# A change to a kernel

A Trainium2 kernel in raw Bass. Each change is traced through the code before it is run; then its result is given, and at the end why.

## The inputs

The reference program's inputs, by name, type and shape:

~~~text
x: float32 [3125, 256]
src: int32 [50000]
dst: int32 [50000]
edge_attr_32: float32 [50000, 32]
L0_gnn_W_down: float32 [64, 256]
L0_gnn_b_down: float32 [64]
L0_gnn_W_time: float32 [64, 32]
L0_gnn_b_time: float32 [64]
L0_gnn_W_fusion: float32 [64, 128]
L0_gnn_b_fusion: float32 [64]
L0_gnn_W_up: float32 [256, 64]
L0_gnn_b_up: float32 [256]
L0_ffn_router_w: float32 [32, 256]
L0_ffn_router_b: float32 [32]
L0_ffn_W1: float32 [32, 256, 64]
L0_ffn_b1: float32 [32, 64]
L0_ffn_W2: float32 [32, 64, 256]
L0_ffn_b2: float32 [32, 256]
~~~

## The kernel

This version passes the check below. Parts that the changes do not touch are left out, as marked.

~~~python
from contextlib import ExitStack
import numpy as np
import concourse.bass as bass
from concourse import mybir
P = 128
NODES, CH, EDGES, ED = 3125, 256, 50000, 32
AD = 64
EXPERTS = 32
NB = -(-NODES // P)
CHUNKS, PAIRS, BATCH = 7, 4, 7
CT = PAIRS * 2 * BATCH
ET = CHUNKS * CT
GRP, GRPS = 4, 5
PIECE = GRPS * GRP
ST = PAIRS * PIECE
assert ET * P >= EDGES and ST >= CT + NB - 1 and ST <= P
ROW = AD + 2
PER_BANK, SLOT = 7, 72
BANK = 512
XT = NB + EXPERTS - 1
PRE = 5
NG = NB // PRE
PRE_HALVES = range(0, 2), range(2, PRE)
assert NB % PRE == 0
UP = AD + EXPERTS + 1
RING = 8
TROW = CH + 2
NO_NODE = NB * P - 1
assert NO_NODE >= NODES
EPS = 1e-5
f32, bf16, i32, u32 = mybir.dt.float32, mybir.dt.bfloat16, mybir.dt.int32, mybir.dt.uint32
ALU, ACT = mybir.AluOpType, mybir.ActivationFunctionType
AXX = mybir.AxisListType.X
ds = bass.ds
class Count:
    def __init__(self, eng, sem):
        self.eng, self.sem, self.n = eng, sem, 0
    def after(self, ins):
        ins.then_inc(self.sem, 1)
        self.n = self.n + 1
        self.eng.wait_ge(self.sem, self.n)
    def loop(self, i, start, stop, steps, body):
        n0 = self.n
        self.n = n0 + (i - start) * steps
        base = self.n
        body(i)
        self.n = n0 + (stop - start) * steps
def program(nc, x, src, attr_3, attr_1, wd_t, bd, wt_t, bt, wf_t, bf, wu_t, bu, wu_b, rw_t, rb, w1, b1, w2, b2, out):
    ctx = ExitStack()
    with ctx:
        def sb(name, shape, dt=f32):
            return ctx.enter_context(nc.sbuf_tensor(name, shape, dt))
        def sem(name):
            return ctx.enter_context(nc.semaphore(name))
        edges_sorted = nc.dram_tensor("edges_sorted", (CHUNKS * P * ST, ROW), f32, kind="Internal").ap()
        tokens = nc.dram_tensor("tokens", (NB * P, TROW), f32, kind="Internal").ap()
        table = sb("table", [1, CHUNKS + 1, P], i32)
        ident = sb("ident", [P, P])
        ones = sb("ones", [P, P])
        before = sb("before", [P, P])
# ... lines 61 to 80 left out
        pos_h = sb("pos_h", [P, CT], i32)
        pos_l = sb("pos_l", [P, CT], i32)
        cend = sb("cend", [P, EXPERTS + 1])
        cnt = sb("cnt", [P, EXPERTS])
        nt_i = sb("nt_i", [P, EXPERTS], i32)
        nt = sb("nt", [P, EXPERTS])
        tend = sb("tend", [P, EXPERTS])
        base = sb("base", [P, EXPERTS])
        le = sb("le", [P, EXPERTS])
        off = sb("off", [P, 1])
        attr_sb = sb("attr_sb", [3 * ED + 1, 2, 3 * P])
        ring = sb("ring", [P, 2, BATCH * ROW])
        idx_ring = sb("idx_ring", [P, 2, BATCH], u32)
        edges_sb = sb("edges_sb", [P, 2, PIECE * ROW])
        node_oh = sb("node_oh", [P, GRPS, GRP * P])
        bt_sb = sb("bt_sb", [1, AD])
        wd_sb = sb("wd_sb", [P, 2, AD + EXPERTS])
        bd_sb = sb("bd_sb", [AD, 1])
        wt_sb = sb("wt_sb", [3 * ED + 1, 3 * AD])
        wf_sb = sb("wf_sb", [P, AD])
        bf_sb = sb("bf_sb", [AD, 1])
        wu_sb = sb("wu_sb", [UP, CH + 2 * EXPERTS])
        wub_sb = sb("wub_sb", [P, 2, UP])
        rw_sb = sb("rw_sb", [P, 2, EXPERTS])
        rwc = wd_sb[:, :, AD:AD + EXPERTS]
        rb_sb = sb("rb_sb", [P, EXPERTS])
        b1_sb = sb("b1_sb", [P, EXPERTS * AD])
        w1_sb = sb("w1_sb", [P, EXPERTS * 2 * AD])
        w2_sb = sb("w2_sb", [AD + 1, EXPERTS * CH])
        token = sb("token", [P, NB, TROW])
        xs = token[:, :, 0:CH]
        nrm = sb("nrm", [P, PRE, CH])
        tmean = sb("tmean", [P, NB * AD])
        combT = sb("combT", [P, NB * P])
        mean5 = sb("mean5", [P, PRE, 2 * AD])
        stats = sb("stats", [P, PRE, 6])
        mv5 = sb("mv5", [P, PRE, 2])
        mv = sb("mv", [P, NB, 2])
        rstd = sb("rstd", [P, NB])
        gain = sb("gain", [P, NB])
        rcount = sb("rcount", [P, NB])
        xT = sb("xT", [P, 3, 2 * P])
        lgT_all = sb("lgT_all", [P, NB * P])
        lgT = lgT_all[0:AD + EXPERTS, :]
        fT = sb("fT", [UP, PRE * P])
        hT = sb("hT", [AD + 1, 2 * P])
        parts = sb("parts", [P, NB, 2 * EXPERTS])
        logits_sb = parts[:, :, EXPERTS:2 * EXPERTS]
        top = sb("top", [P, NB])
        from_last = sb("from_last", [P, EXPERTS])
        hid = sb("hid", [P, 2, AD])
        tok_in = sb("tok_in", [P, RING, TROW])
        place_oh = combT[:, 0:NB * P // 2].bitcast(bf16)
        tok_res = combT[:, 0:RING * CH].rearrange("p (r c) -> p r c", r=RING)
        lefts = lgT_all[:, 0:NB * XT].bitcast(bf16).rearrange("p (b k t) -> p b k t", b=NB, k=2)
        perm = sb("perm", [P, XT], u32)
        perm_f = sb("perm_f", [P, XT])
        sums = ctx.enter_context(nc.psum_tensor("sums", [P, 4 * BANK], f32))
        tfp = ctx.enter_context(nc.psum_tensor("tfp", [P, 2 * BANK], f32))
        trp = ctx.enter_context(nc.psum_tensor("trp", [P, BANK], f32))
        mmp = ctx.enter_context(nc.psum_tensor("mmp", [P, BANK], f32))
        banks = [sums[:, k * BANK:(k + 1) * BANK] for k in range(4)]
        tf_p = [tfp[:, h * BANK:(h + 1) * BANK] for h in range(2)]
        HALF = PRE * P // 2
        fused_p = [mmp[0:AD, 0:HALF], trp[0:AD, 0:HALF]]
        up_p = [banks[r % 4][:, 0:CH + 2 * EXPERTS] for r in range(PRE)]
        rw_sum, wur_p = banks[2][:, 0:EXPERTS], banks[3][0:UP, 0:EXPERTS]
        perm_p = trp[:, 0:2 * XT]
        nf_p = banks[0][0:AD + EXPERTS, 0:P]
        tok_p = [b[:, 0:2 * P] for b in tf_p]
        hid_p = [b[:, 0:AD] for b in (mmp, trp)]
        hT_p = [b[0:AD, 0:P] for b in banks[2:4]]
# ... lines 153 to 155 left out
        consts = sem("consts")
        ones_set = sem("ones_set")
        src_in, x_in, gw_in, mw_in, late_in = sem("src_in"), sem("x_in"), sem("gw_in"), sem("mw_in"), sem("late_in")
        cleared = sem("cleared")
# ... lines 160 to 171 left out
        tr_done, tr_copied, nf_done, nf_ready = sem("tr_done"), sem("tr_copied"), sem("nf_done"), sem("nf_ready")
        mean_ready, mt_done, mt_copied, fu_done, fu_ready, up_done, x1_ready = (
            sem("mean_ready"), sem("mt_done"), sem("mt_copied"), sem("fu_done"), sem("fu_ready"), sem("up_done"), sem("x1_ready"))
        tok_built, tok_normed, tok_out = sem("tok_built"), sem("tok_normed"), sem("tok_out")
        rw_summed, rwc_ready, wur_done, wur_ready = sem("rw_summed"), sem("rwc_ready"), sem("wur_done"), sem("wur_ready")
# ... lines 177 to 183 left out
        started = {f: 1 for f in (*ring_ready, tr_copied, nf_ready, tr_done, fu_ready, x1_ready, up_done,
                                  mt_done, lg_kept, lg_ready)}
        started |= {f: 2 for f in oh_used}
        def settled(eng):
            eng.sem_inc(passed[eng.engine], 1)
        passed = {eng.engine: sem(f"passed_{name}") for name, eng in
                  (("dve", nc.vector), ("pool", nc.gpsimd), ("pe", nc.tensor))}
        def expert_steps(eng, step, group=None, after=3):
            def steps(t, n=RING):
                for r in range(n):
                    if r % 4 == 0:
                        values = (group(t + r),) if group else ()
                    step(t + r, r, *values)
            steps(0)
            steps(RING)
            with eng.Fori(2, XT // RING) as m:
                steps(m * RING)
            steps(XT, after)
        LATE = 4 + 4 * 3
        block = ctx.enter_context(nc.Block())
        @block.sync
        def _(sp):
            sp.dma_start(src_i[:, :], src.rearrange("(p t) -> p t", p=P)).then_inc(src_in, 16)
            def clear(c, i):
                dst = edges_sorted[:, :].rearrange("(c p j) f -> c p (j f)", c=CHUNKS, p=P)
                sp.dma_start(dst[ds(c, 1), :, i * PIECE * ROW:(i + 1) * PIECE * ROW].rearrange("o p n -> (o p) n"),
                             empty_row[:, :]).then_inc(cleared, 16)
            def attributes(q, first=False):
                for h in range(2):
                    if not first:
                        sp.wait_ge(tf_done[h], q)
                    sp.dma_start(attr_sb[0:3 * ED, h, 0:2 * P], attr_3[:, ds((2 * q + h) * 2 * P, 2 * P)]).then_inc(attr_in[h], 16)
                    sp.dma_start(attr_sb[0:ED, h, 2 * P:3 * P], attr_1[:, ds((2 * q + h) * P, P)]).then_inc(attr_in[h], 16)
            def load_piece(c, i):
                if i == 0:
                    for h in range(2):
                        sp.wait_ge(scattered[h], BATCH * 16 * PAIRS * (c + 1))
                sp.wait_ge(oh_used[-1], 1 + PAIRS * c + i)
                sp.dma_start(edges_sb[:, i % 2, :], edges_sorted[:, :].rearrange("(c p j) f -> c p (j f)", c=CHUNKS, p=P)
                             [ds(c, 1), :, i * PIECE * ROW:(i + 1) * PIECE * ROW].rearrange("o p n -> (o p) n")
                             ).then_inc(edges_in[i % 2], 16)
# ... lines 225 to 254 left out
            def stage(s, ahead=None, first=False, last=False):
                for i in range(PAIRS):
                    if i == PAIRS - 1 and not last or i < PAIRS - 1 and not first:
                        attributes(PAIRS * s + i + 1)
                    if ahead:
                        ahead(s, i)
                    if i == 0:
                        load_piece(s - 1, 0)
                        load_piece(s - 1, 1)
                    elif i < PAIRS - 1:
                        load_piece(s - 1, i + 1)
            def clear_next(s, i):
                if i == 0:
                    sp.wait_ge(cleared, 16 * PAIRS * (s + 2))
                clear(s + 2, i)
            def share(s, i):
                clear_next(s, i)
                if i == 0:
                    n = EXPERTS // 4 * 2 * AD
                    sp.dma_start(w1_sb[:, ds((s - 1) * n, n)], w1[:, ds((s - 1) * n, n)]).then_inc(late_in, 16)
                elif i == 1:
                    n = EXPERTS // 4 * CH
                    sp.dma_start(w2_sb[0:AD, ds((s - 1) * n, n)], w2[:, ds((s - 1) * n, n)]).then_inc(late_in, 16)
                    sp.dma_start(w2_sb[AD:AD + 1, ds((s - 1) * n, n)], b2[:, ds((s - 1) * n, n)]).then_inc(late_in, 16)
            stage(1, share, first=True)
            with sp.Fori(2, CHUNKS - 2) as s:
                stage(s, share)
            stage(CHUNKS - 2)
            stage(CHUNKS - 1, last=True)
            for i in range(PAIRS):
                load_piece(CHUNKS - 1, i)
            with sp.Fori(0, NG) as g:
                sp.wait_ge(tok_built, 2 * (g + 1))
                sp.wait_ge(x1_ready, 1 + PRE * (g + 1))
# ... lines 289 to 291 left out
        def _(pool):
# ... lines 293 to 299 left out
            pool.iota(part_i[:, :], pattern=[[1, 1]], base=0, channel_multiplier=1).then_inc(consts, 1)
            pool.memset(ident[:, :], 0.0).then_inc(pool_step, 1)
            pool.memset(before[:, :], 0.0).then_inc(pool_step, 1)
            pool.wait_ge(pool_step, 4)
            pool.affine_select(out=before[:, :], in_=before[:, :], compare_op=ALU.is_ge, fill=1.0,
                               base=0, pattern=[[-1, P]], channel_multiplier=1).then_inc(consts, 1)
            pool.affine_select(out=ident[:, :], in_=ident[:, :], compare_op=ALU.not_equal, fill=1.0,
                               base=0, pattern=[[-1, P]], channel_multiplier=1).then_inc(consts, 1)
            with pool.Fori(0, CHUNKS) as s:
                pool.wait_ge(cleared, 16 * PAIRS * (s + 1))
                settled(pool)
                with pool.Fori(0, PAIRS) as i:
                    for h in range(2):
                        pool.wait_ge(ring_ready[h], 1 + 3 * (PAIRS * s + i + 1))
# ... lines 314 to 318 left out
            pool.wait_ge(perm_ready, 1)
            pool.wait_ge(tok_out, 16 * NG)
            def gather(t):
                pool.indirect_dma_start(tok_in[:, t % RING, :], None, tokens[:, :],
                                        bass.IndirectOffsetOnAxis(ap=perm[:, t:t + 1], axis=0)).then_inc(tok_loaded[t % RING], 16)
# ... lines 324 to 335 left out
        def _(act):
            def batches(q, first=False, between=lambda h: None):
                for h in range(2):
                    act.wait_ge(tf_done[h], q + 1)
                    if not first:
                        act.wait_ge(scattered[h], BATCH * 16 * q)
                    r = ring[:, h, :].rearrange("p (j f) -> p j f", f=ROW)
                    act.activation(r[:, :, 0:AD], tfp[:, h * BANK:h * BANK + BATCH * AD].rearrange("p (j f) -> p j f", f=AD),
                                   ACT.Relu).then_inc(ring_ready[h], 1)
                    act.activation(r[:, :, ROW - 1], lo[:, ds((2 * q + h) * BATCH, BATCH)], ACT.Copy).then_inc(ring_ready[h], 1)
                    act.activation(idx_ring[:, h, :], rows_i[:, ds((2 * q + h) * BATCH, BATCH)], ACT.Copy
                                   ).then_inc(ring_ready[h], 1)
                    between(h)
            def stdev(ready, blocks):
                act.wait_ge(var_ready, ready)
                act.activation(rstd[:, blocks], mv[:, blocks, 1], ACT.Sqrt, bias=epsb[:, 0:1]).then_inc(std_ready, 1)
            def stdev_x1(g):
                stdev(NG + g + 1, ds(g * PRE, PRE))
            act.wait_ge(ones_set, 1)
            act.wait_ge(rows_ready, 1)
            def prepare_group(g):
                def norm(r):
                    act.wait_ge(tr_done, 1 + g * PRE + r + 1)
                    act.activation(xT[:, r % 3, :], trp[:, 0:2 * P], ACT.Copy).then_inc(tr_copied, 1)
                def features(r):
                    b = g * PRE + r
                    act.wait_ge(nf_done, b + 1)
                    act.activation(combT[0:AD, ds(b * P, P)], nf_p[0:AD, :], ACT.Relu, bias=bd_sb[:, 0:1]).then_inc(nf_ready, 1)
                    act.activation(lgT[AD:AD + EXPERTS, ds(b * P, P)], nf_p[AD:AD + EXPERTS, :], ACT.Copy).then_inc(lg_kept, 1)
                def half(h):
                    if h == 0:
                        norm(0)
                    for r in PRE_HALVES[h]:
                        if r + 1 < PRE:
                            norm(r + 1)
                        features(r)
                return half
            batches(0, first=True)
            batches(1)
            stdev(NG, slice(0, NB))
            act.wait_ge(mw_in, 16 * 6)
            with act.Fori(2, PAIRS) as i:
                batches(i, between=prepare_group(i - 2))
            act.wait_ge(rows_ready, 2)
            batches(PAIRS, between=prepare_group(2))
            batches(PAIRS + 1, between=prepare_group(3))
            batches(PAIRS + 2, between=prepare_group(4))
            batches(PAIRS + 3)
            act.wait_ge(rows_ready, 3)
            batches(2 * PAIRS)
            with act.Fori(2, CHUNKS - 1) as s:
                with act.Fori(0, PAIRS - 1) as i:
                    batches(PAIRS * s + i + 1)
                act.wait_ge(rows_ready, s + 2)
                batches(PAIRS * (s + 1))
            with act.Fori(PAIRS * (CHUNKS - 1) + 1, PAIRS * CHUNKS) as q:
                batches(q)
            act.wait_ge(late_in, 16 * LATE)
            act.wait_ge(lg_kept, 1 + NB)
            def means_transposed(g):
                act.wait_ge(mt_done, 1 + g + 1)
                act.activation(combT[AD:P, ds(g * PRE * P, 4 * P)], tf_p[0][AD:P, :], ACT.Copy).then_inc(mt_copied, 1)
                act.activation(combT[AD:P, ds((g * PRE + 4) * P, P)], tf_p[1][AD:P, 0:P], ACT.Copy).then_inc(mt_copied, 1)
            def fused(g):
                act.wait_ge(fu_done, g + 1)
                act.wait_ge(up_done, 1 + PRE * g)
                act.activation(fT[AD:AD + EXPERTS, :], lgT[AD:AD + EXPERTS, ds(g * (PRE * P), PRE * P)], ACT.Copy).then_inc(fu_ready, 1)
                for k, half in enumerate(fused_p):
                    act.activation(fT[0:AD, k * HALF:(k + 1) * HALF], half, ACT.Relu, bias=bf_sb[:, 0:1]).then_inc(fu_ready, 1)
            means_transposed(0)
            fused(0)
            means_transposed(1)
            with act.Fori(1, NG - 1) as g:
                fused(g)
                means_transposed(g + 1)
                stdev_x1(g - 1)
            fused(NG - 1)
            stdev_x1(NG - 2)
            stdev_x1(NG - 1)
            def step(t, r):
                h = r % 2
                if not (isinstance(t, int) and t >= XT):
                    act.wait_ge(tok_tr, t + 1)
                    if not (isinstance(t, int) and t < 2):
                        act.wait_ge(hid_done, t - 1)
                    act.activation(xT[:, h, :], tok_p[h], ACT.Copy).then_inc(tok_trc, 1)
                j = t - 2
                if not (isinstance(t, int) and (j < 0 or j >= XT)):
                    act.wait_ge(ht_done, j + 1)
                    if not (isinstance(t, int) and j < 2):
                        act.wait_ge(o_done, j - 1)
                    act.activation(hT[0:AD, h * P:(h + 1) * P], hT_p[h], ACT.Relu).then_inc(ht_ready, 1)
            expert_steps(act, step)
        @block.vector
        def _(dve):
            st = Count(dve, dve_step)
            V = nc.vector
            dve.wait_ge(consts, 3)
            V.memset(wt_sb[:, :], 0.0).then_inc(wt_zero, 1)
            V.memset(wu_sb[:, :], 0.0).then_inc(wu_zero, 1)
            V.memset(ones[:, :], 1.0).then_inc(dve_step, 1)
            V.memset(attr_sb[3 * ED:3 * ED + 1, :, :], 1.0).then_inc(dve_step, 1)
            V.memset(ring[:, :, :].rearrange("p h (j f) -> p h j f", f=ROW)[:, :, :, AD], 1.0).then_inc(dve_step, 1)
            V.memset(hT[AD:AD + 1, :], 1.0).then_inc(dve_step, 1)
            V.memset(epsb[:, :], EPS).then_inc(dve_step, 1)
            V.memset(cend[:, 0:1], 0.0).then_inc(dve_step, 1)
            V.memset(slot_w[:, :], float(SLOT)).then_inc(dve_step, 1)
            V.tensor_copy(iota[:, :], iota_i[:, :]).then_inc(dve_step, 1)
            V.tensor_copy(part[:, :], part_i[:, :]).then_inc(dve_step, 1)
            st.n = 9
            dve.wait_ge(dve_step, st.n)
            V.memset(slot_w[:, PER_BANK - 1:NB:PER_BANK], float(BANK - (PER_BANK - 1) * SLOT)).then_inc(ones_set, 1)
            dve.wait_ge(ones_set, 1)
            V.memset(mean5[:, :, :], 0.0).then_inc(ones_set, 1)
            V.memset(fT[UP - 1:UP, :], 1.0).then_inc(ones_set, 1)
            V.tensor_scalar(blocks_left[:, :], iota[:, 0:NB], -1.0, float(NB - 1), ALU.mult, ALU.add).then_inc(ones_set, 1)
            V.tensor_scalar(parts_left[:, :], part[:, :], -1.0, float(P - 1), ALU.mult, ALU.add).then_inc(ones_set, 1)
            V.tensor_scalar(from_last[:, :], iota[:, 0:EXPERTS], -1.0, float(EXPERTS), ALU.mult, ALU.add).then_inc(ones_set, 1)
            dve.wait_ge(src_in, 16)
            st.after(V.tensor_scalar(tmp_i[:, :], src_i[:, :], 7, None, ALU.logical_shift_right))
            st.after(V.tensor_copy(blk[:, :], tmp_i[:, :]))
            st.after(V.tensor_scalar(tmp_i[:, :], src_i[:, :], P - 1, None, ALU.bitwise_and))
            st.after(V.tensor_copy(lo[:, :], tmp_i[:, :]))
            flat = lambda a: a.rearrange("p b t -> p (b t)")
            def ranking(key, n, w, c, row_of, weight, last, table_out):
                oh = flat(onehot[:, :, :])[:, 0:w * n].rearrange("p (b t) -> p b t", t=n)
                cu = flat(cum[:, :, :])[:, 0:w * n].rearrange("p (b t) -> p b t", t=n)
                def count():
                    st.after(V.tensor_tensor(oh, key.rearrange("p (o t) -> p o t", o=1).to_broadcast([P, w, n]),
                                             iota[:, 0:w].rearrange("p (b o) -> p b o", o=1).to_broadcast([P, w, n]),
                                             ALU.is_equal))
                    st.after(V.tensor_tensor_scan(flat(cu), ones[:, 0:1].to_broadcast([P, w * n]), flat(oh), 0.0,
                                                  ALU.mult, ALU.add))
                    st.after(V.tensor_copy(cend[:, 1:w + 1], cu[:, :, n - 1]))
                    V.tensor_tensor(cnt[:, 0:w], cend[:, 1:w + 1], cend[:, 0:w], ALU.subtract).then_inc(cnt_ready, 1)
                def place():
                    dve.wait_ge(cnt_sum, c + 1)
                    st.after(V.tensor_scalar(nt_i[:, 0:w], total_p[:, 0:w], float(P - 1), None, ALU.add))
                    st.after(V.tensor_scalar(nt_i[:, 0:w], nt_i[:, 0:w], 7, None, ALU.logical_shift_right))
                    st.after(V.tensor_copy(nt[:, 0:w], nt_i[:, 0:w]))
                    st.after(V.tensor_tensor_scan(tend[:, 0:w], ones[:, 0:1].to_broadcast([P, w]), nt[:, 0:w], 0.0,
                                                  ALU.mult, ALU.add))
                    st.after(V.tensor_tensor(base[:, 0:w], tend[:, 0:w], nt[:, 0:w], ALU.subtract))
                    st.after(V.scalar_tensor_tensor(base[:, 0:w], base[:, 0:w], float(P), before_p[:, 0:w], ALU.mult, ALU.add))
                    st.after(V.scalar_tensor_tensor(base[:, 0:w], base[:, 0:w], -1.0, cend[:, 0:w], ALU.add, ALU.subtract))
                    st.after(V.tensor_scalar(le[:, 0:w], tend[:, 0:w], part[:, 0:1], None, ALU.is_le))
                    st.after(V.tensor_tensor(le[:, 0:w], le[:, 0:w], weight, ALU.mult))
                    V.reduce_sum(off[:, :], le[:, 0:w], axis=AXX).then_inc(off_ready, 1)
                    st.after(V.tensor_tensor(cu, cu, base[:, 0:w].rearrange("p (b o) -> p b o", o=1).to_broadcast([P, w, n]),
                                             ALU.add))
                    st.after(V.tensor_tensor(cu, cu, oh, ALU.mult))
                    st.after(V.reduce_sum(pos[:, 0:n], cu.rearrange("p b t -> p t b"), axis=AXX))
                    row_of()
                def tabulate():
                    dve.wait_ge(off_row, c + 1)
                    V.tensor_scalar(table_out, table_p, last, None, ALU.min).then_inc(table_ready, 1)
                return count, place, tabulate
            def rank_edges(c):
                def rows():
                    st.after(V.tensor_copy(pos_i[:, :], pos[:, 0:CT]))
                    st.after(V.tensor_scalar(pos_h[:, :], pos_i[:, :], 7, None, ALU.logical_shift_right))
                    st.after(V.tensor_scalar(pos_l[:, :], pos_i[:, :], P - 1, None, ALU.bitwise_and))
                    st.after(V.tensor_scalar(pos_l[:, :], pos_l[:, :], float(ST), None, ALU.mult))
                    st.after(V.tensor_tensor(pos[:, 0:CT], pos_l[:, :], pos_h[:, :], ALU.add))
                    V.tensor_tensor(rows_i[:, ds(c * CT, CT)], pos[:, 0:CT], chunk_base[:, ds(c, 1)].to_broadcast([P, CT]),
                                    ALU.add).then_inc(rows_ready, 1)
                return ranking(blk[:, ds(c * CT, CT)], CT, NB, c, rows, slot_w[:, :], float(4 * BANK),
                               table[0:1, ds(c, 1), :].rearrange("a o t -> a (o t)"))
            st.after(V.tensor_scalar(chunk_base[:, :], iota[:, 0:CHUNKS], float(P * ST), None, ALU.mult))
            n0 = st.n
            for part_of_it in rank_edges(0):
# ... lines 507 to 511 left out
            for k in range(2):
                V.scalar_tensor_tensor(rwc[:, k, :], rw_sum, -1.0 / CH, rw_sb[:, k, :], ALU.mult, ALU.add).then_inc(rwc_ready, 1)
            dve.wait_ge(x_in, 16)
            def block_stats(b, r):
                settled(dve)
                V.bn_stats(stats[:, r, :], xs[:, ds(b, 1), :].rearrange("p o c -> p (o c)")).then_inc(dve_step, 1)
            def group_stats(g):
                st.n = st.n + PRE
                dve.wait_ge(dve_step, st.n)
                settled(dve)
                for r in range(PRE):
                    V.bn_aggr(mv5[:, r, :], stats[:, r, :]).then_inc(dve_step, 1)
                st.n = st.n + PRE
                dve.wait_ge(dve_step, st.n)
                V.tensor_copy(mv[:, ds(PRE * g, PRE), :], mv5[:, :, :]).then_inc(var_ready, 1)
            with dve.Fori(0, NG) as g:
                def all_stats(g):
                    for r in range(PRE):
                        block_stats(PRE * g + r, r)
                    group_stats(g)
                st.loop(g, 0, NG, 2 * PRE, all_stats)
            dve.wait_ge(std_ready, 1)
            st.after(V.tensor_scalar(gain[:, :], rstd[:, :], 1.0, None, ALU.add))
# ... lines 535 to 537 left out
            V.tensor_copy(wu_sb[:, CH:CH + EXPERTS], wur_p).then_inc(wur_ready, 1)
            V.tensor_copy(wu_sb[AD:AD + EXPERTS, CH + EXPERTS:CH + 2 * EXPERTS], ident[AD:AD + EXPERTS, AD:AD + EXPERTS]
                          ).then_inc(wur_ready, 1)
            def normed(to, b, ready):
                xb = xs[:, ds(b, 1), :].rearrange("p o c -> p (o c)")
                V.tensor_scalar(to, xb, mv[:, ds(b, 1), 0], rstd[:, ds(b, 1)], ALU.subtract, ALU.mult).then_inc(ready, 1)
                return xb
            with dve.Fori(0, NG) as g:
                def norm(g):
                    dve.wait_ge(tr_done, 1 + PRE * g)
                    for r in range(PRE):
                        normed(nrm[:, r, :], PRE * g + r, xn_ready)
                    dve.wait_ge(xn_ready, PRE * g + PRE)
                    group = xs[:, ds(PRE * g, PRE), :]
                    st.after(V.tensor_tensor(group, group, nrm[:, :, :], ALU.add))
                st.loop(g, 0, NG, 1, norm)
            for part_of_it in rank_edges(2):
                part_of_it()
            def node_onehots(c, i):
                n = PAIRS * c + i
                dve.wait_ge(edges_in[i % 2], 16 * (PAIRS // 2 * c + i // 2 + 1))
                for r in range(GRPS):
                    dve.wait_ge(oh_used[r], 2 + n)
                    rows = edges_sb[:, i % 2, r * GRP * ROW:(r + 1) * GRP * ROW].rearrange("p (j f) -> p j f", f=ROW)
                    V.tensor_tensor(node_oh[:, r, :].rearrange("p (j n) -> p j n", n=P),
                                    rows[:, :, ROW - 1:ROW].to_broadcast([P, GRP, P]),
                                    iota[:, :].rearrange("p (o n) -> p o n", o=1).to_broadcast([P, GRP, P]),
                                    ALU.is_equal).then_inc(oh_ready[r], 1)
            with dve.Fori(1, CHUNKS - 2) as s:
                def mid(s):
                    parts = rank_edges(s + 2)
                    for i in range(PAIRS):
                        node_onehots(s - 1, i)
                        if i < len(parts):
                            parts[i]()
                st.loop(s, 1, CHUNKS - 2, steps, mid)
            for c in range(CHUNKS - 3, CHUNKS):
                for i in range(PAIRS):
                    node_onehots(c, i)
            for r in range(GRPS):
                dve.wait_ge(oh_used[r], 2 + PAIRS * CHUNKS)
            dve.wait_ge(nf_ready, 1 + NB)
            for k in range(4):
                a, z = k * PER_BANK, min(NB, (k + 1) * PER_BANK)
                sl = slots[:, k, 0:(z - a) * SLOT].rearrange("p (b f) -> p b f", f=SLOT)
                st.after(V.tensor_scalar(rcount[:, a:z], sl[:, :, AD], 1.0, None, ALU.max))
            st.after(V.reciprocal(rcount[:, :], rcount[:, :]))
            for k in range(4):
                a, z = k * PER_BANK, min(NB, (k + 1) * PER_BANK)
                sl = slots[:, k, 0:(z - a) * SLOT].rearrange("p (b f) -> p b f", f=SLOT)
                st.after(V.tensor_tensor(tmean[:, a * AD:z * AD].rearrange("p (b f) -> p b f", f=AD), sl[:, :, 0:AD],
                                         rcount[:, a:z].rearrange("p (b o) -> p b o", o=1).to_broadcast([P, z - a, AD]),
                                         ALU.mult))
            def means(g):
                dve.wait_ge(mt_done, 1 + g)
                V.tensor_copy(mean5[:, :, AD:2 * AD], tmean[:, ds(g * PRE * AD, PRE * AD)].rearrange("p (b f) -> p b f", f=AD)
                              ).then_inc(mean_ready, 1)
            def add_group(g):
                for r in range(PRE):
                    b = PRE * g + r
                    xb = xs[:, ds(b, 1), :].rearrange("p o c -> p (o c)")
                    dve.wait_ge(up_done, 1 + b + 1)
                    lg = parts[:, ds(b, 1), :].rearrange("p o e -> p (o e)")
                    V.tensor_tensor(xb, xb, up_p[r][:, 0:CH], ALU.add).then_inc(x1_ready, 1)
                    V.tensor_copy(lg, up_p[r][:, CH:CH + 2 * EXPERTS]).then_inc(lg_ready, 1)
                    dve.wait_ge(x1_ready, 1 + b + 1)
                    block_stats(b, r)
                group_stats(g)
            def route_group(g):
                blocks = ds(PRE * g, PRE)
                lg = parts[:, blocks, EXPERTS:2 * EXPERTS]
                by_block = lambda a: a[:, blocks].rearrange("p (b o) -> p b o", o=1).to_broadcast([P, PRE, EXPERTS])
                by_expert = lambda a: a[:, :].rearrange("p (o e) -> p o e", o=1).to_broadcast([P, PRE, EXPERTS])
                dve.wait_ge(std_ready, 1 + g + 1)
                st.after(V.reciprocal(rstd[:, blocks], rstd[:, blocks]))
                V.tensor_copy(token[:, blocks, CH:CH + 1], mv[:, blocks, 0:1]).then_inc(tok_built, 1)
                V.tensor_copy(token[:, blocks, CH + 1:CH + 2], rstd[:, blocks].rearrange("p (b o) -> p b o", o=1)
                              ).then_inc(tok_built, 1)
                dve.wait_ge(lg_ready, 1 + PRE * (g + 1))
                st.after(V.tensor_tensor(lg, lg, by_block(gain), ALU.mult))
                st.after(V.tensor_tensor(lg, lg, parts[:, blocks, 0:EXPERTS], ALU.add))
                st.after(V.tensor_tensor(lg, lg, by_block(rstd), ALU.mult))
                st.after(V.tensor_tensor(lg, lg, by_expert(rb_sb), ALU.add))
                settled(dve)
                st.after(V.reduce_max(top[:, blocks], lg, axis=AXX))
                st.after(V.tensor_tensor(lg, lg, by_block(top), ALU.is_equal))
                st.after(V.tensor_tensor(lg, lg, by_expert(from_last), ALU.mult))
                settled(dve)
                st.after(V.reduce_max(top[:, blocks], lg, axis=AXX))
                st.after(V.tensor_scalar(blk[:, blocks], top[:, blocks], -1.0, float(EXPERTS), ALU.mult, ALU.add))
            ROUTE_STEPS = 10
            means(0)
            means(1)
            add_group(0)
            with dve.Fori(1, NG - 1) as g:
                def step(g):
                    means(g + 1)
                    add_group(g)
                    route_group(g - 1)
                st.loop(g, 1, NG - 1, 2 * PRE + ROUTE_STEPS, step)
            route_group(NG - 2)
            add_group(NG - 1)
            route_group(NG - 1)
            def tokens_of_tiles():
                st.after(V.tensor_copy(pos_i[:, 0:NB], pos[:, 0:NB]))
                st.after(V.tensor_scalar(pos_h[:, 0:NB], pos_i[:, 0:NB], 7, None, ALU.logical_shift_right))
                st.after(V.tensor_scalar(pos_l[:, 0:NB], pos_i[:, 0:NB], P - 1, None, ALU.bitwise_and))
                in_tile = lambda a: a[:, 0:NB].rearrange("p (b o) -> p b o", o=1)
                first, second = lefts[:, :, 0, :], lefts[:, :, 1, :]
                st.after(V.tensor_tensor(first, in_tile(pos_h).to_broadcast([P, NB, XT]),
                                         iota[:, 0:XT].rearrange("p (o t) -> p o t", o=1).to_broadcast([P, NB, XT]), ALU.is_equal))
                V.tensor_scalar(second, first, parts_left[:, 0:1], None, ALU.mult).then_inc(oh_built, 1)
                dve.wait_ge(oh_built, 1)
                V.tensor_tensor(first, first, in_tile(blocks_left).to_broadcast([P, NB, XT]), ALU.mult).then_inc(oh_built, 1)
                for g in range(NG):
                    a = g * PRE
                    V.tensor_tensor(place_oh[:, a * P:(a + PRE) * P].rearrange("p (b j) -> p b j", j=P),
                                    pos_l[:, a:a + PRE].rearrange("p (b o) -> p b o", o=1).to_broadcast([P, PRE, P]),
                                    iota[:, :].rearrange("p (o j) -> p o j", o=1).to_broadcast([P, PRE, P]),
                                    ALU.is_equal).then_inc(oh_built, 1)
            for part_of_it in ranking(blk[:, 0:NB], NB, EXPERTS, CHUNKS, tokens_of_tiles, ones[:, 0:EXPERTS], float(EXPERTS - 1),
                                      table[0:1, CHUNKS, :]):
                part_of_it()
            dve.wait_ge(perm_summed, 1)
            st.after(V.tensor_scalar(perm_f[:, :], perm_p[:, 0:XT], -float(P), float(NO_NODE), ALU.mult, ALU.add))
            V.tensor_tensor(perm[:, :], perm_f[:, :], perm_p[:, XT:2 * XT], ALU.subtract).then_inc(perm_ready, 1)
            dve.wait_ge(late_in, 16 * LATE)
            dve.wait_ge(tr_done, 1 + NB)
            dve.wait_ge(table_ready, CHUNKS + 1)
            def tile_expert(t):
                fixed = isinstance(t, int)
                first = max(0, t - 2) if fixed else t - 2
                n = min(4, XT - first) if fixed else 4
                _, e = nc.values_load_multi_w_load_instructions(
                    table[0:1, CHUNKS, ds(first, n)], engines=[mybir.EngineType.DVE], min_val=0, max_val=EXPERTS - 1,
                    skip_runtime_bounds_check_because="clamped to the last expert")
                lead = t - first if fixed else 2
                return {k - lead: v for k, v in enumerate(e)}
            def step(t, r, expert):
                fixed = isinstance(t, int)
                if not (fixed and t >= XT):
                    dve.wait_ge(tok_loaded[r], 2 * (t - r) + 16)
                    if not (fixed and t < 4):
                        dve.wait_ge(tok_tr, t - 3)
                    V.tensor_scalar(nrm[:, r % 4, :], tok_in[:, r, 0:CH], tok_in[:, r, CH:CH + 1], tok_in[:, r, CH + 1:CH + 2],
                                    ALU.subtract, ALU.mult).then_inc(tok_normed, 1)
                j = t - 2
                if not (fixed and (j < 0 or j >= XT)):
                    dve.wait_ge(hid_done, j + 1)
                    if not (fixed and j < 2):
                        dve.wait_ge(ht_done, j - 1)
                    V.tensor_tensor(hid[:, r % 2, :], hid_p[r % 2], b1_sb[:, ds(expert[r % 4 - 2] * AD, AD)], ALU.add
                                    ).then_inc(hid_ready, 1)
                j, r = t - 4, (r - 4) % RING
                if not (fixed and (j < 0 or j >= XT)):
                    dve.wait_ge(o_done, j + 1)
                    if not (fixed and j < RING):
                        dve.wait_ge(stored[r], 2 * (j - r))
                    V.scalar_tensor_tensor(tok_res[:, r, 0:CH], res_p[r % 2], 0.0, tok_in[:, r, 0:CH], ALU.max, ALU.add
                                           ).then_inc(o_ready, 1)
            expert_steps(dve, step, tile_expert, 4)
        @block.tensor
        def _(pe):
            T = nc.tensor
            def rank_sums(c, w):
                pe.wait_ge(cnt_ready, c + 1)
                T.matmul(before_p[:, 0:w], before[:, :], cnt[:, 0:w], start=True, stop=True)
                T.matmul(total_p[:, 0:w], ones[:, :], cnt[:, 0:w], start=True, stop=True).then_inc(cnt_sum, 1)
            def rank_row(c):
                pe.wait_ge(off_ready, c + 1)
                T.matmul(table_p, off[:, 0:1], ident[:, :], start=True, stop=True).then_inc(off_row, 1)
            def time_features(q, between=lambda h: None):
                for h in range(2):
                    pe.wait_ge(attr_in[h], 32 * (q + 1))
                    pe.wait_ge(ring_ready[h], 1 + 3 * q)
                    for a in range(2):
                        T.matmul(tf_p[h][:, a * 3 * AD:(a + 1) * 3 * AD], attr_sb[:, h, a * P:(a + 1) * P], wt_sb[:, :],
                                 start=True, stop=True)
                    last = T.matmul(tf_p[h][:, 6 * AD:7 * AD], attr_sb[0:ED, h, 2 * P:3 * P], wt_sb[0:ED, 0:AD],
                                    start=True, stop=False)
                    last = T.matmul(tf_p[h][:, 6 * AD:7 * AD], ones[0:1, :], bt_sb[:, :], start=False, stop=True)
                    last.then_inc(tf_done[h], 1)
                    between(h)
            def reduce_piece(c, i):
                pe.wait_ge(edges_in[i % 2], 16 * (PAIRS // 2 * c + i // 2 + 1))
                for r in range(GRPS):
                    t0 = i * PIECE + r * GRP
                    _, place = nc.values_load_multi_w_load_instructions(
                        table[0:1, ds(c, 1), t0:t0 + GRP].rearrange("a o t -> a (o t)"), engines=[mybir.EngineType.PE],
                        min_val=0, max_val=3 * BANK + 4 * SLOT,
                        skip_runtime_bounds_check_because="a sum of slot widths up to the spare slot")
                    pe.wait_ge(oh_ready[r], c * PAIRS + i + 1)
                    for j in range(GRP):
                        a = (r * GRP + j) * ROW
                        last = T.matmul(sums[:, ds(place[j], AD + 1)], node_oh[:, r, j * P:(j + 1) * P],
                                        edges_sb[:, i % 2, a:a + AD + 1], start=False, stop=True, skip_group_check=True)
                    last.then_inc(oh_used[r], 1)
            pe.wait_ge(consts, 5)
            pe.wait_ge(ones_set, 1)
            pe.wait_ge(gw_in, 16 * 7)
            rank_sums(0, NB)
# ... lines 739 to 744 left out
            def prepare_group(g):
                def transposed(r):
                    b = g * PRE + r
                    pe.wait_ge(xn_ready, b + 1)
                    pe.wait_ge(tr_copied, 1 + b)
                    for k in range(2):
                        last = T.transpose(trp[:, k * P:(k + 1) * P], nrm[:, r, k * P:(k + 1) * P], ident[:, :])
                    last.then_inc(tr_done, 1)
                def features(r):
                    b = g * PRE + r
                    pe.wait_ge(tr_copied, 1 + b + 1)
                    pe.wait_ge(nf_ready, 1 + b)
                    pe.wait_ge(lg_kept, 1 + b)
                    for k in range(2):
                        last = T.matmul(nf_p, wd_sb[:, k, :], xT[:, r % 3, k * P:(k + 1) * P], start=(k == 0), stop=(k == 1))
                    last.then_inc(nf_done, 1)
                def half(h):
                    if h == 0:
                        transposed(0)
                    for r in PRE_HALVES[h]:
                        if r + 1 < PRE:
                            transposed(r + 1)
                        features(r)
# ... lines 768 to 775 left out
            last.then_inc(wur_done, 1)
            with pe.Fori(0, PRE - 1) as g:
                time_features(g + 3, between=prepare_group(g))
            last_group = prepare_group(PRE - 1)
            last_group(0)
            rank_sums(2, NB)
            last_group(1)
            rank_row(2)
            time_features(PAIRS + PRE - 2)
            pe.wait_ge(nf_ready, 1 + NB)
            pe.wait_ge(lg_kept, 1 + NB)
            pe.wait_ge(wur_ready, 2)
            for k in range(4):
                T.matmul(slots[:, k, :], zrow[:, 0:P], zrow[:, :], start=True, stop=True)
            def stage(s, ranks=True, ahead=0, last=False):
                for i in range(PAIRS):
                    if i >= ahead and not (last and i == PAIRS - 1):
                        time_features(s * PAIRS + i + 1)
                    if i == 0:
                        pe.wait_ge(table_ready, s)
                    if i == 2 and ranks:
                        rank_row(s + 2)
                    reduce_piece(s - 1, i)
                    if i == 0 and ranks:
                        rank_sums(s + 2, NB)
            stage(1, ahead=3)
            with pe.Fori(2, CHUNKS - 2) as s:
                stage(s)
            stage(CHUNKS - 2, ranks=False)
            stage(CHUNKS - 1, ranks=False, last=True)
            pe.wait_ge(table_ready, CHUNKS)
            for i in range(PAIRS):
                reduce_piece(CHUNKS - 1, i)
            pe.wait_ge(late_in, 16 * LATE)
            def mean_rows(g):
                pe.wait_ge(mean_ready, g + 1)
                for r in range(PRE):
                    to = tf_p[r // 4][:, r % 4 * P:(r % 4 + 1) * P]
                    last = T.transpose(to, mean5[:, r, :], ident[:, :])
                last.then_inc(mt_done, 1)
            def fuse(g):
                pe.wait_ge(mt_copied, 2 * g + 2)
                pe.wait_ge(fu_ready, 1 + 3 * g)
                for k in range(2):
                    last = T.matmul(fused_p[k], wf_sb[:, :], combT[:, ds(g * (PRE * P) + k * HALF, HALF)], start=True, stop=True)
                last.then_inc(fu_done, 1)
            def up(g):
                pe.wait_ge(fu_ready, 1 + 3 * g + 3)
                for r in range(PRE):
                    if r in (0, 4):
                        pe.wait_ge(x1_ready, 1 + PRE * g + r // 4)
                        pe.wait_ge(lg_ready, 1 + PRE * g + r // 4)
                    T.matmul(up_p[r], fT[:, r * P:(r + 1) * P], wu_sb[:, :], start=True, stop=True).then_inc(up_done, 1)
            mean_rows(0)
            with pe.Fori(0, NG - 1) as g:
                fuse(g)
                mean_rows(g + 1)
                up(g)
            fuse(NG - 1)
            up(NG - 1)
            pe.wait_ge(x1_ready, 1 + NB)
            pe.wait_ge(lg_ready, 1 + NB)
            rank_sums(CHUNKS, EXPERTS)
            rank_row(CHUNKS)
            for b in range(NB):
                if b % PRE == 0:
                    pe.wait_ge(oh_built, 2 + b // PRE + 1)
                last = T.matmul(perm_p, place_oh[:, b * P:(b + 1) * P], lefts[:, b, :, :].rearrange("p k t -> p (k t)"),
                                start=(b == 0), stop=(b == NB - 1))
            last.then_inc(perm_summed, 1)
            pe.wait_ge(perm_ready, 1)
            pe.wait_ge(table_ready, CHUNKS + 1)
            def tile_experts(t):
                fixed = isinstance(t, int)
                first = max(0, t - 3) if fixed else t - 3
                n = min(6, XT - first) if fixed and t >= XT else 6
                _, e = nc.values_load_multi_w_load_instructions(
                    table[0:1, CHUNKS, ds(first, n)], engines=[mybir.EngineType.PE], min_val=0, max_val=EXPERTS - 1,
                    skip_runtime_bounds_check_because="clamped to the last expert")
                lead = t - first if fixed else 3
                return {k - lead: v for k, v in enumerate(e)}
            def step(t, r, expert):
                fixed = isinstance(t, int)
                h, o = r % 2, (r + 1) % 2
                if not (fixed and t >= XT):
                    pe.wait_ge(tok_normed, t + 1)
                    if not (fixed and t < 2):
                        pe.wait_ge(tok_trc, t - 1)
                    for k in range(2):
                        last = T.transpose(tok_p[h][:, k * P:(k + 1) * P], nrm[:, r % 4, k * P:(k + 1) * P], ident[:, :])
                    last.then_inc(tok_tr, 1)
                j = t - 1
                if not (fixed and (j < 0 or j >= XT)):
                    e = expert[r % 4 - 1]
                    pe.wait_ge(tok_trc, j + 1)
                    if not (fixed and j < 2):
                        pe.wait_ge(hid_ready, j - 1)
                    for k in range(2):
                        last = T.matmul(hid_p[o], xT[:, o, k * P:(k + 1) * P], w1_sb[:, ds(e * (2 * AD) + k * AD, AD)],
                                 start=(k == 0), stop=(k == 1))
                    last.then_inc(hid_done, 1)
                j = t - 2
                if not (fixed and (j < 0 or j >= XT)):
                    pe.wait_ge(hid_ready, j + 1)
                    if not (fixed and j < 2):
                        pe.wait_ge(ht_ready, j - 1)
                    settled(pe)
                    T.transpose(hT_p[h], hid[:, h, :], ident[:, :]).then_inc(ht_done, 1)
                j = t - 3
                if not (fixed and (j < 0 or j >= XT)):
                    e = expert[r % 4 - 3]
                    pe.wait_ge(ht_ready, j + 1)
                    if not (fixed and j < 2):
                        pe.wait_ge(o_ready, j - 1)
                    T.matmul(res_p[o], hT[:, o * P:(o + 1) * P], w2_sb[:, ds(e * CH, CH)], start=True, stop=True
                             ).then_inc(o_done, 1)
            expert_steps(pe, step, tile_experts)
_ARGS = ["x", "src", "attr_3", "attr_1", "wd_t", "bd", "wt_t", "bt", "wf_t", "bf", "wu_t", "bu", "wu_b", "rw_t", "rb", "w1", "b1", "w2", "b2"]
def kernel(**inputs):
    import concourse.bacc as bacc
    from concourse.bass_utils import run_bass_kernel_spmd
    a = {k: np.ascontiguousarray(v) for k, v in inputs.items()}
# ... lines 898 to 923 left out
    for name in _ARGS:
        maps[f"{name}_dram"] = arrays[name]
        aps.append(nc.dram_tensor(f"{name}_dram", arrays[name].shape, mybir.dt.from_np(arrays[name].dtype),
                                  kind="ExternalInput").ap())
    out = nc.dram_tensor("out_dram", (NODES, CH), f32, kind="ExternalOutput").ap()
# ... lines 929 to 932 left out
~~~

## The check

Each version is built for the chip and then run in the instruction-level simulator with its race detector on. The run must end, and the outputs must be finite and agree with the reference within bounds. A version can fail by a data race, a semaphore race, a deadlock, NaN or inf, wrong values, a read of memory that it has not written, or a refusal by the build. The simulator fills memory that was never written with NaN and refuses most reads of bytes that still belong to an earlier tile.

## Change 1, to the kernel above

~~~diff
--- before.py
+++ after.py
@@ -112,7 +112,6 @@
         nrm = sb("nrm", [P, PRE, CH])
         tmean = sb("tmean", [P, NB * AD])
         combT = sb("combT", [P, NB * P])
-        mean5 = sb("mean5", [P, PRE, 2 * AD])
         stats = sb("stats", [P, PRE, 6])
         mv5 = sb("mv5", [P, PRE, 2])
         mv = sb("mv", [P, NB, 2])
@@ -394,8 +393,8 @@
             act.wait_ge(lg_kept, 1 + NB)
             def means_transposed(g):
                 act.wait_ge(mt_done, 1 + g + 1)
-                act.activation(combT[AD:P, ds(g * PRE * P, 4 * P)], tf_p[0][AD:P, :], ACT.Copy).then_inc(mt_copied, 1)
-                act.activation(combT[AD:P, ds((g * PRE + 4) * P, P)], tf_p[1][AD:P, 0:P], ACT.Copy).then_inc(mt_copied, 1)
+                act.activation(combT[AD:P, ds(g * PRE * P, 4 * P)], tf_p[0][0:AD, :], ACT.Copy).then_inc(mt_copied, 1)
+                act.activation(combT[AD:P, ds((g * PRE + 4) * P, P)], tf_p[1][0:AD, 0:P], ACT.Copy).then_inc(mt_copied, 1)
             def fused(g):
                 act.wait_ge(fu_done, g + 1)
                 act.wait_ge(up_done, 1 + PRE * g)
@@ -446,7 +445,6 @@
             dve.wait_ge(dve_step, st.n)
             V.memset(slot_w[:, PER_BANK - 1:NB:PER_BANK], float(BANK - (PER_BANK - 1) * SLOT)).then_inc(ones_set, 1)
             dve.wait_ge(ones_set, 1)
-            V.memset(mean5[:, :, :], 0.0).then_inc(ones_set, 1)
             V.memset(fT[UP - 1:UP, :], 1.0).then_inc(ones_set, 1)
             V.tensor_scalar(blocks_left[:, :], iota[:, 0:NB], -1.0, float(NB - 1), ALU.mult, ALU.add).then_inc(ones_set, 1)
             V.tensor_scalar(parts_left[:, :], part[:, :], -1.0, float(P - 1), ALU.mult, ALU.add).then_inc(ones_set, 1)
@@ -585,13 +583,9 @@
             for k in range(4):
                 a, z = k * PER_BANK, min(NB, (k + 1) * PER_BANK)
                 sl = slots[:, k, 0:(z - a) * SLOT].rearrange("p (b f) -> p b f", f=SLOT)
-                st.after(V.tensor_tensor(tmean[:, a * AD:z * AD].rearrange("p (b f) -> p b f", f=AD), sl[:, :, 0:AD],
+                V.tensor_tensor(tmean[:, a * AD:z * AD].rearrange("p (b f) -> p b f", f=AD), sl[:, :, 0:AD],
                                          rcount[:, a:z].rearrange("p (b o) -> p b o", o=1).to_broadcast([P, z - a, AD]),
-                                         ALU.mult))
-            def means(g):
-                dve.wait_ge(mt_done, 1 + g)
-                V.tensor_copy(mean5[:, :, AD:2 * AD], tmean[:, ds(g * PRE * AD, PRE * AD)].rearrange("p (b f) -> p b f", f=AD)
-                              ).then_inc(mean_ready, 1)
+                                         ALU.mult).then_inc(mean_ready, 1)
             def add_group(g):
                 for r in range(PRE):
                     b = PRE * g + r
@@ -626,12 +620,9 @@
                 st.after(V.reduce_max(top[:, blocks], lg, axis=AXX))
                 st.after(V.tensor_scalar(blk[:, blocks], top[:, blocks], -1.0, float(EXPERTS), ALU.mult, ALU.add))
             ROUTE_STEPS = 10
-            means(0)
-            means(1)
             add_group(0)
             with dve.Fori(1, NG - 1) as g:
                 def step(g):
-                    means(g + 1)
                     add_group(g)
                     route_group(g - 1)
                 st.loop(g, 1, NG - 1, 2 * PRE + ROUTE_STEPS, step)
@@ -808,10 +799,13 @@
                 reduce_piece(CHUNKS - 1, i)
             pe.wait_ge(late_in, 16 * LATE)
             def mean_rows(g):
-                pe.wait_ge(mean_ready, g + 1)
+                pe.wait_ge(mean_ready, min(-(-PRE * (g + 1) // PER_BANK), 4))
+                if g:
+                    pe.wait_ge(mt_copied, 2 * g)
                 for r in range(PRE):
-                    to = tf_p[r // 4][:, r % 4 * P:(r % 4 + 1) * P]
-                    last = T.transpose(to, mean5[:, r, :], ident[:, :])
+                    to = tf_p[r // 4][0:AD, r % 4 * P:(r % 4 + 1) * P]
+                    a = (PRE * g + r) * AD
+                    last = T.transpose(to, tmean[:, a:a + AD], ident[:, :])
                 last.then_inc(mt_done, 1)
             def fuse(g):
                 pe.wait_ge(mt_copied, 2 * g + 2)
@@ -827,7 +821,7 @@
                         pe.wait_ge(lg_ready, 1 + PRE * g + r // 4)
                     T.matmul(up_p[r], fT[:, r * P:(r + 1) * P], wu_sb[:, :], start=True, stop=True).then_inc(up_done, 1)
             mean_rows(0)
-            with pe.Fori(0, NG - 1) as g:
+            for g in range(NG - 1):
                 fuse(g)
                 mean_rows(g + 1)
                 up(g)
~~~

### Trace

1. The diff, hunk by hunk.
- `mean5` is dropped: [P, 5, 128] f32, 2560 bytes per partition.
- ACT `means_transposed` reads `tf_p[..][0:AD]` instead of `[AD:P]` and still writes `combT[AD:P]`.
- The `mean5` memset goes, and with it one increment of `ones_set`.
- The four `tmean` writes lose `st.after`. Each now increments `mean_ready`. `means`, with its wait on `mt_done`, is removed.
- The calls `means(0)`, `means(1)` and `means(g + 1)` go.
- PE `mean_rows` waits for `mean_ready` at a computed count, waits for `mt_copied` at 2g when g > 0, and transposes `tmean` slices into 64 partitions of `tf_p`.
- The PE loop over g becomes a Python loop.

2. Sizes. NB = 25, NG = 5, PRE = 5, PER_BANK = 7, AD = 64. The four `tmean` writes cover blocks 0..6, 7..13, 14..20 and 21..24. `-(-PRE * (g + 1) // PER_BANK)` gives 1, 2, 3, 3, 4 for g = 0..4. Group 0 reads blocks 0..4 (write 1), group 1 reads 5..9 (write 2), group 2 reads 10..14 (write 3), group 3 reads 15..19 (write 3), and group 4 reads 20..24 (write 4). Each transpose reads only bytes whose increment was awaited. DVE makes four increments, so the last wait can be met.

3. Are the transposes well formed? The input is `tmean[:, a:a + AD]`, [128, 64]. The output is [64, 128] at partitions 0..63. Four outputs fill 512 f32 columns, one bank, and r = 4 goes to `tf_p[1]`. `a` reaches (20 + 4) * 64 = 1536, ending at 1600 = NB * AD. The loop is unrolled, so `min` and `a` see Python integers. `fuse` and `up` accept integers, since they use them through `ds` and in wait counts. Every wait value in `fuse` and `up` equals the one the dynamic loop computed.

4. Does the ACT copy still give the same rows? Before, `mean5` had zeros in columns 0..63 and the means in 64..127, so the means appeared at PSUM partitions 64..127. Now they appear at 0..63 and the copy moves them to `combT` partitions 64..127. Both ranges start on a quadrant boundary and hold 64 partitions, and `[AD:P]` against `[0:AD]` agree in shape. ACT may read PSUM and write SBUF. The Trainium skill does not state a ban on different input and output start quadrants; its Vector engine page even models instructions whose inputs and outputs have start quadrants tracked separately.

5. Could `mean_rows(g + 1)` overwrite `tf_p` while ACT still copies? `means_transposed` makes two increments of `mt_copied` per group. Before `mean_rows(1)` PE has waited for 2, and before `mean_rows(4)` for 8. ACT's copies of groups 0..3 give exactly 8. The new wait closes this.

6. Could `mean_rows(0)` overwrite `tf_p` while ACT's last `batches` read it? `load_piece(CHUNKS - 1, 0)` waits for both `scattered` at 7 * 16 * 28, which needs every ring filled by ACT. PE's final `reduce_piece` waits for that piece in `edges_in`. That chain orders the last ACT read before the transposes.

7. Count bookkeeping. `st.after` disappears from four writes together with its four increments of `dve_step`, so `st.n` and the semaphore still agree. The loop's steps are 2 * 5 + 10 = 20. `add_group` makes 5 `bn_stats` and 5 `bn_aggr`, and `route_group` has 10 `st.after` calls. `means` contributed none.

8. `ones_set` now ends at 5, not 6. The printed waits ask for 1 only. Several stretches are left out, so a wait for 6 cannot be excluded there; the verdict does not rest on one.

9. What did the removed DVE waits order besides `tmean`? The `tmean` writes read `slots[:, k, ...]`. The definition of `slots` is among left-out lines, but `reduce_piece` accumulates into `sums[:, ds(place[j], AD + 1)]` with places up to `3 * BANK + 4 * SLOT`, PE zeroes `slots[:, k, :]` for k in 0..3, and DVE takes the sums from it. So `slots` is the view of the four `sums` banks. `up_p[r]` is `banks[r % 4][:, 0:320]`, the same banks. Write k = 2 reads columns 0 to about 500 of bank 2, and write k = 3 reads columns 0 to about 280 of bank 3.

10. In the old code all four reads were awaited by `st.after`, then `means(0)` incremented `mean_ready`, then PE's `mean_rows(0)` waited for 1. Hence every PE instruction after it, `up(0)` included, followed all four reads.

11. New order on PE: `mean_rows(0)` waits for `mean_ready` 1. `fuse(0)` waits for `mt_copied` 2 and `fu_ready` 1. `mean_rows(1)` waits for `mean_ready` 2. Then `up(0)` waits for `fu_ready` 4, and at r = 0 for `x1_ready` 1 and `lg_ready` 1. It writes bank 0, bank 1, bank 2 and bank 3. The largest `mean_ready` value seen so far is 2, so the reads of banks 0 and 1 are ordered. Does anything order the reads of banks 2 and 3?

12. Candidates. `x1_ready` and `lg_ready` are in `started` with 1, so the value 1 comes from initialisation and not from `add_group(0)`. `fu_ready` up to 4 comes from ACT `fused(0)`, which waits for `fu_done` 1 and `up_done` 1, the latter also a starting value. ACT's `means_transposed(0)` waits for `mt_done` 2 from PE. Its earlier waits, `late_in` and `lg_kept`, do not depend on DVE's reads k = 2 and 3. `wait_ge(x1_ready, 2)` stands at r = 4, after the matmuls into banks 2 and 3. No chain remains.

13. The typical interval is favourable: by the Vector page's PSUM figure, each of the two remaining DVE reads takes about 0.6 µs, while PE must pass transposes, ACT copies, fusing matmuls and three more ACT instructions. That is timing, not an edge. The PSUM page requires bank × quadrant accesses of two engines to be guarded by semaphore, and calls unsynchronised ones a collision. Here the columns overlap too, and the write destroys the sums that DVE reads.

14. Later groups: `up(1)` waits for `x1_ready` 6, which `add_group(0)` supplies after all four reads on DVE. Only `up(0)`, r = 2 and r = 3, is exposed. `combT`'s reuse as `place_oh` still follows `up_done`, which follows PE's reads through `fuse`.

15. Forecast: values and counts would come out right in the usual timing and no cycle appears in the printed lines. The missing edge between DVE's `slots` reads of banks 2 and 3 and PE's `up(0)` writes exists on every schedule, so a race detector should report it first. The remaining doubt is whether it judges by ordering or by actual overlap, together with the unseen `ones_set` lines.

Verdict before the run: it fails with a data race (chance of passing: 20 in 100).

### Result

The version failed with a data race.

~~~text
PsumBankConflict: PSUM bank conflict (core 0): PE WRITE(sums) and the earlier DVE READ(sums) both use PSUM bank 2, partitions 0-31, and nothing orders them: the earlier instruction is DVE instruction #428 and engine PE is only synchronized with DVE instructions through #427.
Prior Instruction I-2394 : DVE TensorTensor out=[dt.float32@tmean_set+896:[[1600, 128], [1, 448]]] in=[dt.float32@sums_set+1024:[[2048, 128], [72, 7], [1, 64]], dt.float32@rcount_set+14:[[25, 128], [1, 7], [0, 64]]] op=AluOpType.mult  update:S[mean_ready]++1
Current Instruction I-6865 :  PE Matmult out=[dt.float32@sums_set+1024:[[2048, 128], [1, 320]]] in=[dt.float32@wu_sb_set:[[320, 97], [1, 320]], dt.float32@fT_set+256:[[640, 97], [1, 128]]] start_tensor_calc=True stop_tensor_calc=True tile_size=(128, 128) tile_position=(0, 0)  update:S[up_done]++1
~~~

## Trying a fix

Steps 11 and 12 found this: PE Matmult I-6865 is `up(0)` at r = 2, and DVE #428 is the third `tmean` product, still reading bank 2. PE knows DVE only through #427, `mean_ready` 2. Waits for 3 and 4 before banks 2 and 3 supply the edges.

~~~diff
--- before.py
+++ after.py
@@ -820,4 +820,6 @@
                         pe.wait_ge(x1_ready, 1 + PRE * g + r // 4)
                         pe.wait_ge(lg_ready, 1 + PRE * g + r // 4)
+                    if g == 0 and r in (2, 3):
+                        pe.wait_ge(mean_ready, r + 1)
                     T.matmul(up_p[r], fT[:, r * P:(r + 1) * P], wu_sb[:, :], start=True, stop=True).then_inc(up_done, 1)
             mean_rows(0)
~~~

Product k increments `mean_ready` to k + 1, so each new wait orders PE after the read of the bank it overwrites. The four increments depend on nothing from `up(0)`, so no cycle arises. Later groups follow through `x1_ready`. The remaining risks are a second conflict hidden behind the first, and a left-out line that counts `ones_set` to 6, which is unlikely since the run got this far. Chance of passing: 88 in 100.

The patched version passed the check.

The run confirms that with the two waits the reported fault is gone and the check finds no other; the patched version was not run on a chip. They cure it and keep the whole change, giving up only the unordered overlap of `up(0)` with the last two products. "still reading bank 2" says more than the message, which reports a missing order, not an overlap. The bank 3 wait was not tested alone.

## Why change 1 failed

The rule that decides is the message's: two engines' uses of one PSUM bank in the same 32-partition quadrant must be ordered.

Before the change, DVE awaited all four reads before `means(0)` raised `mean_ready`, and `mean_rows(0)` waited for that value, so all of `up(0)` followed them.

A chip can be harmed too. The PSUM page says such a collision raises an error and gives readers wrong data, and here the write also replaces sums still to be read. The harm needs an overlap or an early write.

The trace in hindsight. Steps 11 and 12 decided it. The same gap for bank 3 at r = 3 follows from the printed waits, though no run showed it, as the failing run stopped earlier.

Step 13 is false where it says "each of the two remaining DVE reads takes about 0.6 µs": with `120 + FD` cycles at 0.96 GHz, 448 elements take about 0.59 µs, but the last read has 256 elements and takes about 0.39 µs. It also says too much where it has the PSUM page call unsynchronised accesses a collision: the page means accesses at the same time, which missing order only allows.

Step 5 credits the wrong wait where it says "The new wait closes this": `fuse(g)` runs before `mean_rows(g + 1)` and already waits for `mt_copied` at 2g + 2, the same value, so the new wait adds nothing.

The checker's method, left open in step 15, is settled: it judged by ordering. Step 8's doubt about `ones_set` in left-out lines is settled for the simulator by the patched version, which still has five increments and passes. Step 9 inferred `slots` from its uses, its definition being left out; the message bears it out.

To carry over. When one semaphore wait after a whole series of PSUM reads is split into a count per read, check each later use of those banks by another engine, not only the consumers of the results, against the count that its engine has awaited, directly or through a chain of other waits; a wait met by a starting value orders none of those reads.
